# A change to a kernel

A Trainium2 kernel in raw Bass. Each change is traced through the code before it is run; then its result is given, and at the end why.

## The inputs

From the reference program:

~~~python
kernel_name = 'mk_gnn_preln_d2_gnn_r8_a77a34'
~~~

The reference program's inputs, by name, type and shape:

~~~text
x: float32 [12500, 64]
src: int32 [412500]
dst: int32 [412500]
edge_attr_16: float32 [412500, 16]
L0_gnn_W: float32 [64, 64]
L0_gnn_b: float32 [64]
L1_gnn_W_l: float32 [64, 64]
L1_gnn_b_l: float32 [64]
L1_gnn_W_r: float32 [64, 64]
L1_gnn_b_r: float32 [64]
L1_gnn_W_e: float32 [16, 64]
L1_gnn_att: float32 [4, 16]
L1_gnn_bias: float32 [64]
L1_gnn_gamma: float32 [64]
L1_gnn_beta: float32 [64]
~~~

## The kernel

This version passes the check below. Parts that the changes do not touch are left out, as marked.

~~~python
import concourse.bass as bass
from concourse import mybir
from contextlib import ExitStack
F32 = mybir.dt.float32
BF16 = mybir.dt.bfloat16
I32 = mybir.dt.int32
I16 = mybir.dt.int16
ALU = mybir.AluOpType
ACT = mybir.ActivationFunctionType
AX = mybir.AxisListType
ENG = mybir.EngineType
N = 12500
E = 412500
C = 64
H = 4
HC = C // H
ED = 16
T = 128
GT = 8
SLOTS = 4
GE = GT * T
BODIES = -(-E // (SLOTS * GE))
GROUPS = BODIES * SLOTS
BLK = -(-(GROUPS * GT) // T)
TILES = BLK * T
NP, NJ = 125, 100
JC = 4
CHUNKS = NJ // JC
NW = N + T
CD = C + H
BIG = 1.0e38
SLOPE = 0.2
LN_EPS = 1e-5
BN_EPS = 1e-5
DEN_EPS = 1e-16
PARTS = 5
JP = NJ // PARTS
JE = 10
ENDS = NJ // JE
REAL = -(-E // T)
FG = 2 * SLOTS
K = 29
DW = 6
PIECES = [range(k, min(k + 5, K)) for k in range(0, K, 5)]
HI = -(-N // T)
FAST = -(-REAL // (FG * GT + K))
DENSE0 = FAST * FG * GT
DENSE = FAST * K
assert DENSE0 + DENSE <= TILES
def gnn_kernel(nc, x, src_cols, dst_rows, dst_cols, first_dst, last_dst, edge_rows, w0, b0, w_l, b_l, w_r, b_r, w_e,
               att, bias, gamma, beta, out):
    ctx = ExitStack()
    with ctx:
        def sb(name, shape, dt=F32):
            return ctx.enter_context(nc.sbuf_tensor(name, shape, dt))
        def pb(name, shape, dt=F32):
            return ctx.enter_context(nc.psum_tensor(name, shape, dt))
        def sem(name):
            return ctx.enter_context(nc.semaphore(name))
        def dram(name, shape, dt=F32):
            return nc.dram_tensor(name, shape, dt, kind="Internal").ap()
# ... lines 62 to 70 left out
        acc0 = arena[0:C, :]
# ... lines 72 to 74 left out
        cont = sb("cont", [CD, TILES], BF16)
        single_prev = sb("single_prev", [CD, TILES], BF16)
        wide = sb("wide", [CD, TILES], BF16)
        by_tiles = sb("by_tiles", [C + 1, TILES], BF16)
        place_row = by_tiles[GT * H:GT * H + 1, :].bitcast(I16)
# ... lines 80 to 83 left out
        RING = SLOTS * GT * C + 2 * GE + HI * 3 * C // 2
        assert RING >= sum(sizes.values())
        ring = sb("ring", [T, RING])
        offs, at = {}, 0
        for key, size in sizes.items():
            offs[key] = at
            at += size
        def piece(key):
            return ring[:, offs[key]:offs[key] + sizes[key]]
        gbuf = piece("g").rearrange("p (s t c) -> p s t c", s=SLOTS, t=GT)
# ... lines 94 to 112 left out
        before = sb("before", [H, GT])
        beforex = sb("beforex", [H, GT * H])
        keep = sb("keep", [CD, 2, 2, GT])
# ... lines 116 to 120 left out
        counts = hs_all[:, 0:T * HI // 2].bitcast(BF16)
        counts_w = hs_all[:, 0:T * HI // 2]
        lo_hot = hs_all[:, T * HI // 2:T * HI // 2 + T].bitcast(BF16).rearrange("p (b l) -> p b l", b=2)
        key_hot = small[:, :].bitcast(BF16).rearrange("p (b k) -> p b k", b=2)
# ... lines 125 to 134 left out
        zero1 = sb("zero1", [T, 1])
# ... lines 136 to 167 left out
        mean = sb("mean", [NP, NJ])
        rstd = sb("rstd", [NP, NJ])
        stat = sb("stat", [NP, 3, C])
        pa = sb("pa", [T, BLK])
        jb = sb("jb", [T, BLK])
        ps_g = pb("ps_g", [T, 2, GT * C])
        ps_s = pb("ps_s", [T, 2, GE])
        ps_x = pb("ps_x", [T, 2, 512])
        ps_e = ps_x[:, 0, :]
        built_to = [ps_x[:, :, 0:DW * HI // 2], ps_g[:, :, 0:DW * HI // 2]]
        dense_ps = ps_g[:, 0, 0:3 * C].rearrange("p (k c) -> p k c", k=3)
        dense_t = ps_g[:, 1, 0:T]
        rows_to = ps_g[:, 0, :]
        ext_ps = ps_g[:, 1, 0:GT * H]
        resc_ps = ps_g[0:CD, 1, T:T + GT]
        lt_ps = ps_e[0:GT * H, 0:T]
        tails_ps = ps_e[0:H, 2 * T:2 * T + GT]
        hist_ps = ps_e[0:GT * H, 3 * T:3 * T + 1]
        def blocks(ap):
            return ap.rearrange("p (b e) -> p b e", e=T)
# ... lines 188 to 210 left out
        def acc_to(c):
            return ps_s[0:NP, c % 2, GE // 2:GE // 2 + JC * C]
# ... lines 213 to 231 left out
        dstf_set, loc_set, start_set, flags_set = sem("dstf_set"), sem("loc_set"), sem("start_set"), sem("flags_set")
# ... lines 233 to 241 left out
        slot_free = sem("slot_free")
        oh_set = [sem("oh_set0"), sem("oh_set1")]
        summed = [sem("summed0"), sem("summed1")]
        lastsum_set, prior_set, joined_set, firsts_sb, firsts_set, acc_set = (
            [sem(f"{n}{k}") for k in range(2)] for n in
            ("lastsum_set", "prior_set", "joined_set", "firsts_sb", "firsts_set", "acc_set"))
        keep_set, drop_set = [sem("keep_set0"), sem("keep_set1")], [sem("drop_set0"), sem("drop_set1")]
        xsum_set, stage_in, split_a, split_v, acc_zero = (
            sem("xsum_set"), sem("stage_in"), sem("split_a"), sem("split_v"), sem("acc_zero"))
        src_in, low_set, keys_set, hot_set, built, zeroed, added = (
            sem("src_in"), sem("low_set"), sem("keys_set"), sem("hot_set"), sem("built"), sem("zeroed"), sem("added"))
        dense_made, part_set, half_set, dsum_set, dsum_t, dense_set = (
            sem("dense_made"), sem("part_set"), sem("half_set"), sem("dsum_set"), sem("dsum_t"), sem("dense_set"))
        gather_done, dense_done, ones_row = sem("gather_done"), sem("dense_done"), sem("ones_row")
        acc_t, x1_set, cent1_set, sq1_set = sem("acc_t"), sem("x1_set"), sem("cent1_set"), sem("sq1_set")
        h1_t, h1t_set, lr_ps, parts_set, rest_set, xl_kept, xr_kept = (
            sem("h1_t"), sem("h1t_set"), sem("lr_ps"), sem("parts_set"), sem("rest_set"), sem("xl_kept"), sem("xr_kept"))
        lr_out = [sem("lr_out0"), sem("lr_out1")]
        xrw_in = [sem(f"xrw_in{s}") for s in range(SLOTS)]
        edge_in = [sem(f"edge_in{s}") for s in range(SLOTS)]
# ... lines 262 to 272 left out
        N_CONST = 14
        N_W = 10 + GT
        COUNTS = -(-(NJ + 1) // GT)
        def wait(eng, s, value):
            if not isinstance(value, int) or value > 0:
                eng.wait_ge(s, value)
        def each_body(eng, body):
            body(0)
            with eng.Fori(1, BODIES - 1) as i:
                body(i)
            body(BODIES - 1)
        def behind(i, s, lag):
            g = i * SLOTS + s - lag
            if isinstance(i, int) and not 0 <= g < GROUPS:
                return None
            return g, (s - lag) % SLOTS, i + (s - lag) // SLOTS
        def chunks_of(q):
            return range(q * JP // JC, (q + 1) * JP // JC) if 0 <= q < PARTS else ()
        def in_registers(engine, row, start, count, largest):
            return nc.values_load_multi_w_load_instructions(
                row[0:1, bass.ds(start, count)], engines=[engine], min_val=0, max_val=largest,
                skip_runtime_bounds_check_because="dst holds node numbers, and the flag bounds the rest")[1]
        def tile_bases(engine, g):
            return in_registers(engine, base_row, g * GT, GT, N)
        def either(eng, engine, fast, general):
            eng.wait_ge(flags_set, 1)
            allowed = nc.values_load_multi_w_load_instructions(
                flag_i[0:1, 0:1], engines=[engine], min_val=0, max_val=1,
                skip_runtime_bounds_check_because="the flag is 0 or 1")[1][0]
            with eng.If(allowed == 1):
                fast()
            with eng.Else():
                general()
        def fast_bodies(eng, body):
            body(0)
            with eng.Fori(1, FAST - 1) as i:
                body(i)
            body(FAST - 1)
        def before_group(i, s):
            return None if isinstance(i, int) and i * FG + s == 0 else i * FG + s - 1
        def rounds(i, s):
            return i * (FG // SLOTS) + s // SLOTS + 1
        block = ctx.enter_context(nc.Block())
        @block.sync
        def _(sp):
# ... lines 318 to 322 left out
            def layer0(i):
                for s in range(SLOTS):
                    wait(sp, gathered[0][s], i * (16 * GT))
                    sp.dma_start(idx[:, s, :], src_cols[:, bass.ds((i * SLOTS + s) * GT, GT)]).then_inc(idx_in[0][s], 16)
            layer0(0)
            for q in range(PARTS):
# ... lines 329 to 335 left out
            sp.wait_ge(xsum_set, 1)
            sp.dma_start(stage[:, 0:HI - 1, :], agg_table[0:(HI - 1) * T, :].rearrange("(h l) c -> l h c", l=T)).then_inc(stage_in, 16)
            sp.dma_start(stage[0:N - (HI - 1) * T, HI - 1, :], agg_table[(HI - 1) * T:N, :]).then_inc(stage_in, 16)
            def fast0(i):
                for s in range(SLOTS if isinstance(i, int) and i == 0 else 0, FG):
                    wait(sp, gathered[0][s % SLOTS], (rounds(i, s) - 1) * (16 * GT))
                    sp.dma_start(idx[:, s % SLOTS, :], src_cols[:, bass.ds((i * FG + s) * GT, GT)]).then_inc(idx_in[0][s % SLOTS], 16)
                    if s == SLOTS:
                        wait(sp, keys_set, i)
                        sp.dma_start(src_d[:], src_cols[:, bass.ds(DENSE0 + i * K, K)]).then_inc(src_in, 16)
            def general0():
                with sp.Fori(1, BODIES - 1) as i:
                    layer0(i)
                layer0(BODIES - 1)
# ... lines 350 to 408 left out
            def gather(layer, n, s, rnd, table, ready, used):
                wait(pool, used, n - SLOTS + 1)
                pool.wait_ge(idx_in[layer][s], 16 * rnd)
                pool.wait_ge(*ready)
                pool.sem_inc(slot_free, 1)
                for t in range(GT):
                    g.indirect_dma_start(out=gbuf[:, s, t, :], out_offset=None, in_=table,
                                         in_offset=bass.IndirectOffsetOnAxis(ap=idx[:, s, t:t + 1], axis=0)
                                         ).then_inc(gathered[layer][s], 16)
            def gather0(n, s, rnd):
                gather(0, n, s, rnd, agg_table, (table_out, 16 * PARTS), summed[0])
# ... lines 420 to 428 left out
        def _(dve):
            v = nc.vector
            steps = [0]
            def link(ins):
                steps[0] += 1
                ins.then_inc(v_step, 1)
                dve.wait_ge(v_step, steps[0])
# ... lines 436 to 471 left out
            def count(k):
                n = min(GT, NJ + 1 - k * GT)
                at = slice(k * GT, k * GT + n)
                dve.wait_ge(found_in[k % 2], sum(16 * min(GT, NJ + 1 - r * GT) for r in range(k % 2, k + 1, 2)))
                wait(dve, counted, k)
                link(v.tensor_tensor(less[:, 0:n, :], found[:, k % 2, 0:n, :],
                                     node_f[:, at].unsqueeze(2).to_broadcast([NP, n, T]), ALU.is_lt))
                v.tensor_reduce(below[:, at], less[:, 0:n, :], AX.X, ALU.add).then_inc(counted, 1)
# ... lines 480 to 504 left out
            v.tensor_tensor(blocks(loc_b), blocks(dst_f), base.unsqueeze(2).to_broadcast([T, BLK, T]),
                            ALU.subtract).then_inc(loc_set, 1)
            v.memset(blocks(start_b)[:, :, 0:1], 0.0)
            link(v.tensor_tensor(blocks(start_b)[:, :, 1:T], blocks(dst_f)[:, :, 1:T], blocks(dst_f)[:, :, 0:T - 1],
# ... lines 509 to 536 left out
            link(v.tensor_scalar(equal_all[0:H, :], equal_all[0:H, :], 2 * BIG, -BIG, ALU.mult, ALU.add))
            v.tensor_tensor(chain, cont[0:H, :], equal_all[0:H, :], ALU.min).then_inc(flags_set, 1)
            for k in range(9, COUNTS):
                count(k)
            dve.wait_ge(counted, COUNTS)
            link(v.scalar_tensor_tensor(below[:], rowblk[:], float(T), below[:], ALU.mult, ALU.add))
            v.tensor_tensor(dinv[:], below[:, 1:NJ + 1], below[:, 0:NJ], ALU.subtract).then_inc(deg_set, 1)
            dve.wait_ge(root_set, 1)
            link(v.reciprocal(dinv[:], dinv[:]))
# ... lines 546 to 553 left out
            link(v.tensor_tensor(xs3, xs3, hs3, ALU.add))
            v.memset(stage[:, HI - 1, :], 0.0).then_inc(xsum_set, 1)
            dve.wait_ge(flags_set, 1)
            dve.wait_ge(loc_out, 16)
            dve.wait_ge(start_out, 16 * H)
            def onehot(layer, g, b):
                wait(dve, summed[layer], g - 1)
                v.tensor_tensor(oh[:, b, :, 0:T - 1], loc[:, bass.ds(g * GT, GT)].unsqueeze(2).to_broadcast([T, GT, T - 1]),
                                iota_b[:, 0:T - 1].unsqueeze(1).to_broadcast([T, GT, T - 1]), ALU.is_equal)
                v.tensor_copy(oh[:, b, :, T - 1], lastm[:, bass.ds(g * GT, GT)]).then_inc(oh_set[layer], 1)
            def windows(b, rows):
                return ps_s[0:rows, b, :].rearrange("p (t n) -> p t n", n=T)
            def carry_lasts(layer, w, b, rows):
                dve.wait_ge(summed[layer], w + 1)
                v.tensor_copy(lastsum[0:rows, b, 1:GT + 1], windows(b, rows)[:, :, T - 1])
                v.tensor_copy(lastsum[0:rows, b, 0:1], lastsum[0:rows, 1 - b, GT:GT + 1]).then_inc(lastsum_set[layer], 1)
            def carry_wide(layer, w, b, rows):
                dve.wait_ge(lastsum_set[layer], w + 1)
                v.tensor_tensor(windows(b, rows)[:, :, T - 1], windows(b, rows)[:, :, T - 1], wide[0:rows, bass.ds(w * GT, GT)],
                                ALU.mult).then_inc(firsts_set[layer], 1)
            def carry_drop(layer, w, b, rows):
                dve.wait_ge(drop_set[layer], w + 1)
                dve.wait_ge(lastsum_set[layer], w + 1)
                v.tensor_tensor(joined[0:rows, :], keep[0:rows, b, 1, :], lastsum[0:rows, b, 0:GT],
                                ALU.mult).then_inc(prior_set[layer], 1)
            def carry_own(layer, w, b, rows):
                dve.wait_ge(prior_set[layer], w + 1)
                v.tensor_tensor(joined[0:rows, :], joined[0:rows, :], windows(b, rows)[:, :, 0], ALU.add).then_inc(joined_set[layer], 1)
            def carry_scan(layer, w, b, rows):
                dve.wait_ge(joined_set[layer], w + 1)
                wait(dve, firsts_sb[layer], w)
                v.tensor_tensor_scan(firsts[0:rows, b, :], keep[0:rows, b, 0, :], joined[0:rows, :],
                                     firsts[0:rows, 1 - b, GT - 1:GT], ALU.mult, ALU.add).then_inc(firsts_sb[layer], 1)
            def carry_firsts(layer, w, b, rows):
                dve.wait_ge(firsts_sb[layer], w + 1)
                v.tensor_copy(windows(b, rows)[:, :, 0], firsts[0:rows, b, :]).then_inc(firsts_set[layer], 1)
            def carry0(w, b):
                at = bass.ds(w * GT, GT)
                v.scalar_tensor_tensor(keep[0:C, b, 0, :], cont[0:C, at], 0.0, single_prev[0:C, at],
                                       ALU.is_gt, ALU.mult).then_inc(keep_set[0], 1)
                carry_lasts(0, w, b, C)
                dve.wait_ge(keep_set[0], w + 1)
                v.scalar_tensor_tensor(keep[0:C, b, 1, :], cont[0:C, at], 0.0, keep[0:C, b, 0, :],
                                       ALU.is_gt, ALU.subtract).then_inc(drop_set[0], 1)
                carry_wide(0, w, b, C)
                carry_drop(0, w, b, C)
                carry_own(0, w, b, C)
                carry_scan(0, w, b, C)
                carry_firsts(0, w, b, C)
            def split_table():
                for h in range(2):
                    at = slice(h * HI // 2, (h + 1) * HI // 2)
                    dve.wait_ge(split_a, h + 1)
                    v.tensor_tensor(stage[:, at], stage[:, at], table3[:, at, 0, :], ALU.subtract).then_inc(split_v, 1)
                for h in range(2):
                    at = slice(h * HI // 2, (h + 1) * HI // 2)
                    dve.wait_ge(split_a, h + 3)
                    dve.wait_ge(split_v, h + 1)
                    v.tensor_tensor(table3[:, at, 2, :], stage[:, at], table3[:, at, 1, :], ALU.subtract).then_inc(split_v, 1)
            def keys(i):
                dve.wait_ge(src_in, 16 * (i + 1))
                v.tensor_scalar(lo_i[:], src_d[:], T - 1, None, ALU.bitwise_and).then_inc(low_set, 1)
                v.tensor_scalar(hi_i[:], src_d[:], T.bit_length() - 1, None, ALU.arith_shift_right).then_inc(low_set, 1)
                dve.wait_ge(low_set, 2 * i + 2)
                v.tensor_copy(lo_f[:], lo_i[:])
                v.scalar_tensor_tensor(key_f[:], loc[:, bass.ds(DENSE0 + i * K, K)], float(HI), hi_i[:],
                                       ALU.mult, ALU.add).then_inc(keys_set, 1)
                dve.wait_ge(keys_set, i + 1)
            def hot(i, k):
                wait(dve, built, i * K + k - (1 if k > 0 else 0))
                v.tensor_scalar(lo_hot[:, k % 2, :], iota_b[:], lo_f[:, k:k + 1], None, ALU.is_equal)
                v.tensor_scalar(key_hot[:, k % 2, :], iota_k[:], key_f[:, k:k + 1], None, ALU.is_equal).then_inc(hot_set, 1)
            def add_counts(i, k, place):
                to = counts[:, bass.ds(place, DW * HI)].rearrange("p (h e) -> p h e", h=2)
                dve.wait_ge(zeroed, 2 * i + 2)
                dve.wait_ge(built, i * K + k + 1)
                wait(dve, added, i * K + k)
                v.tensor_tensor(to, to, built_to[k % 2], ALU.add).then_inc(added, 1)
            def dense_rows(i):
                dve.wait_ge(part_set, i + 1)
                v.tensor_tensor(part3, dense_ps[:, 1, :], part3, ALU.add).then_inc(half_set, 1)
                dve.wait_ge(half_set, i + 1)
                wait(dve, dsum_t, i)
                v.tensor_tensor(dsum[:, C:2 * C], dense_ps[:, 0, :], part3, ALU.add).then_inc(dsum_set, 1)
            def dense_add(i):
                first = in_registers(ENG.DVE, base_row, DENSE0 + i * K, 1, N)[0]
                to = acc0b[:, bass.ds(first, T)]
                dve.wait_ge(acc_zero, 1)
                wait(dve, dense_set, i)
                dve.wait_ge(dsum_t, i + 1)
                v.tensor_tensor(to, to, dense_t[C:2 * C, :], ALU.add).then_inc(dense_set, 1)
            def fast0(i):
                first, last = (isinstance(i, int) and i == at for at in (0, FAST - 1))
                for s in range(FG):
                    onehot(0, i * FG + s, s % 2)
                    w = before_group(i, s)
                    if w is not None:
                        carry0(w, (s - 1) % 2)
                    if s == 0:
                        if first:
                            split_table()
                            keys(0)
                        else:
                            dense_rows(i - 1)
                    if s < len(PIECES):
                        piece = PIECES[s]
                        places = in_registers(ENG.DVE, place_row, i * K + piece[0], len(piece), (T - DW) * HI)
                        for k in piece:
                            hot(i, k)
                            if k == 1 and not first:
                                dense_add(i - 1)
                            if k > piece[0]:
                                add_counts(i, k - 1, places[k - 1 - piece[0]])
                        add_counts(i, piece[-1], places[-1])
                    elif s == len(PIECES) and not last:
                        keys(i + 1)
            def fast_loop():
                fast_bodies(dve, fast0)
                carry0(FAST * FG - 1, 1)
                dense_rows(FAST - 1)
                dense_add(FAST - 1)
                dve.wait_ge(dense_set, FAST)
                dve.sem_inc(dense_done, 1)
            def layer0(i, s):
                n, w = behind(i, s, 0), behind(i, s, 1)
                if n is not None:
                    onehot(0, n[0], s % 2)
                if w is not None:
                    carry0(w[0], w[1] % 2)
            def general_loop():
                each_body(dve, lambda i: [layer0(i, s) for s in range(SLOTS)])
                layer0(BODIES, 0)
                dve.sem_inc(dense_done, 1)
            either(dve, ENG.DVE, fast_loop, general_loop)
            dve.wait_ge(gather_done, 1)
            v.memset(h_turn[C:C + 1], 1.0).then_inc(ones_row, 1)
            def add_sums(q):
                for c in chunks_of(q):
                    dve.wait_ge(acc_t, c + 1)
                    for k in range(JC):
                        j = c * JC + k
                        last = v.scalar_tensor_tensor(xs3[:, j, :], acc_to(c)[:, k * C:(k + 1) * C], dinv[:, j:j + 1],
                                                      xs3[:, j, :], ALU.mult, ALU.add)
                    last.then_inc(x1_set, 1)
            def centre(q):
                at = slice(q * JP, (q + 1) * JP)
                dve.wait_ge(x1_set, (q + 1) * JP // JC)
                link(v.tensor_reduce(mean[:, at], xs3[:, at, :], AX.X, ALU.add))
                link(v.tensor_scalar(mean[:, at], mean[:, at], 1.0 / C, None, ALU.mult))
                v.tensor_tensor(hs3[:, at, :], xs3[:, at, :], mean[:, at].unsqueeze(2).to_broadcast([NP, JP, C]),
                                ALU.subtract).then_inc(cent1_set, 1)
            def variance(q):
                at = slice(q * JP, (q + 1) * JP)
                dve.wait_ge(sq1_set, q + 1)
                link(v.tensor_reduce(rstd[:, at], squares1[:, q % 2], AX.X, ALU.add))
                v.tensor_scalar(rstd[:, at], rstd[:, at], 1.0 / C, None, ALU.mult).then_inc(var_set, 1)
            def normed(q):
                at = slice(q * JP, (q + 1) * JP)
                dve.wait_ge(std_set, q + 2)
                link(v.reciprocal(rstd[:, at], rstd[:, at]))
                dve.wait_ge(cent1_set, q + 1)
                v.scalar_tensor_tensor(hs3[:, at, :], hs3[:, at, :], 0.0, rstd[:, at].unsqueeze(2).to_broadcast([NP, JP, C]),
                                       ALU.max, ALU.mult).then_inc(h_set, 1)
            def split_xr(c):
                b = c % 2
                xr_ps = ps_g[0:NP, b, :].rearrange("p (j k) -> p j k", j=JC)[:, :, C:2 * C]
                dve.wait_ge(parts_set, 3 * c + 2)
                v.tensor_tensor(xr_rest[:, b], xr_ps, xr_parts[:, b, :, 0, :], ALU.subtract).then_inc(rest_set, 1)
                dve.wait_ge(parts_set, 3 * c + 3)
                dve.wait_ge(rest_set, c + 1)
                v.tensor_tensor(xr_parts[:, b, :, 2, :], xr_rest[:, b], xr_parts[:, b, :, 1, :],
                                ALU.subtract).then_inc(xr_kept, 1)
            for q in range(PARTS + 2):
                if q < PARTS:
# ... lines 728 to 736 left out
            def one_hot_t(n, s, rnd):
                dve.wait_ge(edge_in[s], 48 * (rnd + 1))
                wait(dve, g_made, n - 1)
                v.tensor_scalar(oht[:, s % 2, :], locr[:, s, :], part_f[:, 0:1], None, ALU.is_equal).then_inc(oht_set, 1)
# ... lines 741 to 743 left out
            def layer1(i, s):
# ... lines 745 to 764 left out
                if z is not None:
                    at = bass.ds(z * GT, GT)
                    dve.wait_ge(ext_made, 2 * z + 2)
                    wait(dve, summed[1], z - 1)
                    v.tensor_tensor(keep[:, zb, 0, :], resc_ps, single_prev[:, at], ALU.mult).then_inc(keep_set[1], 1)
                    w8 = ext_ps.rearrange("p (t h) -> p t h", t=GT)
                    v.tensor_copy(msg[:, zb, :, C:CD], w8)
                    dve.wait_ge(keep_set[1], z + 1)
                    v.tensor_tensor(keep[:, zb, 1, :], resc_ps, keep[:, zb, 0, :], ALU.subtract).then_inc(drop_set[1], 1)
                    v.tensor_tensor(msg[:, zb, :, 0:C].rearrange("p t (h c) -> p t h c", h=H),
                                    gbuf[:, zs].rearrange("p t (h c) -> p t h c", h=H),
# ... lines 776 to 821 left out
                if y is not None:
                    dve.wait_ge(segmax_set, y + 1)
                    v.tensor_tensor(diff[:, T:T + 1], hist[:], segmax[:, 0:1], ALU.subtract)
                    v.tensor_tensor(diff[:, 0:T], lt_ps, segmax[:], ALU.subtract).then_inc(diff_set, 1)
                if n is not None:
                    dve.wait_ge(prod_set, n + 1)
# ... lines 828 to 831 left out
            def num(c):
                return ps_s[0:NP, c % 2, :].rearrange("p (k e) -> p k e", k=2)[:, :, 0:JE // 2 * CD].rearrange(
                    "p k (j d) -> p k j d", d=CD)
            def rden_of(c):
                return rden[:, c % 2].rearrange("p (k j) h -> p k j h", k=2)
# ... lines 837 to 855 left out
            def sum_squares(q):
                dve.wait_ge(sq_set, q + 1)
                v.tensor_reduce(sq_sum[:, q, :], sq[:, q % 2, :].rearrange("p (j c) -> p c j", c=C), AX.X,
                                ALU.add).then_inc(sqsum_set, 1)
            for q in range(PARTS):
                at = slice(q * JP, (q + 1) * JP)
                v.tensor_tensor(y3[:, at, :], y3[:, at, :], stat[:, 0, :].unsqueeze(1).to_broadcast([NP, JP, C]),
                                ALU.subtract).then_inc(cent_set, 1)
                if q > 0:
                    sum_squares(q - 1)
            sum_squares(PARTS - 1)
            dve.wait_ge(sqsum_ps, 1)
            v.tensor_scalar(stat[:, 2, :], ps_g[0:NP, 1, 0:C], 1.0 / N, None, ALU.mult).then_inc(var_set, 1)
            dve.wait_ge(std_set, PARTS + 2)
            link(v.reciprocal(stat[:, 2, :], stat[:, 2, :]))
            link(v.tensor_tensor(stat[:, 2, :], stat[:, 2, :], gam_s[:], ALU.mult))
            def finish(q):
                at = slice(q * JP, (q + 1) * JP)
                dve.wait_ge(gelu_set, q + 1)
                v.tensor_tensor(hs3[:, at, :], y3[:, at, :], xs3[:, at, :], ALU.add).then_inc(y_done, 1)
# ... lines 876 to 883 left out
        def _(act):
# ... lines 885 to 890 left out
            for to, vec in ((b0_s, b0), (bias_s, bias), (gam_s, gamma), (bet_s, beta)):
                act.dma_start(to[:], vec.partition_broadcast(NP)).then_inc(w_in, 16)
            act.dma_start(att_s[:], att.rearrange("h c -> (h c)").partition_broadcast(T)).then_inc(w_in, 16)
            act.wait_ge(consts_set, N_CONST)
# ... lines 895 to 899 left out
            for c in range(CHUNKS):
                act.wait_ge(h_t, c + 1)
                wait(act, lin_ps, c - 1)
                a.activation(h_turn[0:C, c % 2].rearrange("p k q -> p (k q)"), ps_s[0:C, c % 2, 0:JC * NP],
                             ACT.Copy).then_inc(ht_set, 1)
                if c > 0:
                    act.wait_ge(lin_ps, c)
                    a.activation(hs[:, (c - 1) * JC * C:c * JC * C], ps_g[0:NP, (c - 1) % 2, 0:JC * C], ACT.Copy).then_inc(lin_kept, 1)
            act.wait_ge(lin_ps, CHUNKS)
            a.activation(hs[:, (CHUNKS - 1) * JC * C:], ps_g[0:NP, (CHUNKS - 1) % 2, 0:JC * C], ACT.Copy).then_inc(lin_kept, 1)
            act.wait_ge(deg_set, 1)
            a.activation(dinv[:], dinv[:], ACT.Sqrt, bias=ones[0:NP, 0:1]).then_inc(root_set, 1)
            def keep_sums(layer, w, b, rows, acc):
                bases = tile_bases(ENG.Activation, w)
                act.wait_ge(firsts_set[layer], 2 * w + 2)
                for t in range(GT):
                    wait(act, acc_set[layer], w * GT + t)
                    act.wait_ge(flags_set, 1)
                    a.activation(acc[:, bass.ds(bases[t], T)], ps_s[0:rows, b, t * T:(t + 1) * T],
                                 ACT.Copy).then_inc(acc_set[layer], 1)
            act.wait_ge(flags_set, 1)
            a.activation(arena[:, :], zero1[:, 0:1].to_broadcast([T, NW]), ACT.Copy).then_inc(acc_zero, 1)
            act.wait_ge(acc_zero, 1)
            def split_table():
                act.wait_ge(stage_in, 32)
                act.wait_ge(loc_out, 16)
                act.wait_ge(start_out, 16 * H)
                for k in range(2):
                    for h in range(2):
                        at = slice(h * HI // 2, (h + 1) * HI // 2)
                        wait(act, split_v, h + 1 if k == 1 else 0)
                        a.activation(table3[:, at, k, :], stage[:, at], ACT.Copy).then_inc(split_a, 1)
            def clear(h):
                half = slice(h * T * HI // 4, (h + 1) * T * HI // 4)
                a.activation(counts_w[:, half], zero1[:, 0:1].to_broadcast([T, T * HI // 4]), ACT.Copy).then_inc(zeroed, 1)
            def dense_part(i):
                act.wait_ge(dense_made, i + 1)
                wait(act, dsum_t, i)
                a.activation(part3, dense_ps[:, 2, :], ACT.Copy).then_inc(part_set, 1)
            def fast0(i):
                first = isinstance(i, int) and i == 0
                for s in range(FG):
                    if s == 0:
                        if first:
                            split_table()
                            act.wait_ge(split_v, 4)
                        else:
                            dense_part(i - 1)
                        clear(0)
                    w = before_group(i, s)
                    if w is not None:
                        keep_sums(0, w, (s - 1) % 2, C, acc0)
                    if s == 0:
                        clear(1)
            def fast_loop():
                fast_bodies(act, fast0)
                keep_sums(0, FAST * FG - 1, 1, C, acc0)
                dense_part(FAST - 1)
                act.wait_ge(acc_set[0], FAST * FG * GT)
                act.sem_inc(gather_done, 1)
            def layer0(i, s):
                w = behind(i, s, 1)
                if w is not None:
                    keep_sums(0, w[0], w[1] % 2, C, acc0)
            def general_loop():
                each_body(act, lambda i: [layer0(i, s) for s in range(SLOTS)])
                layer0(BODIES, 0)
                act.wait_ge(acc_set[0], GROUPS * GT)
                act.sem_inc(gather_done, 1)
            either(act, ENG.Activation, fast_loop, general_loop)
            def square(q):
                act.wait_ge(cent1_set, q + 1)
                wait(act, var_set, q)
                a.activation(squares1[:, q % 2].rearrange("p j c -> p (j c)"), hs[:, q * JP * C:(q + 1) * JP * C],
                             ACT.Square).then_inc(sq1_set, 1)
            def root(q):
                at = slice(q * JP, (q + 1) * JP)
                act.wait_ge(var_set, q + 2)
                a.activation(rstd[:, at], rstd[:, at], ACT.Sqrt, bias=eps_ln[:, 0:1]).then_inc(std_set, 1)
            def turned(c):
                act.wait_ge(h1_t, c + 1)
                wait(act, lr_ps, c - 1)
                a.activation(h_turn[0:C, c % 2].rearrange("p k q -> p (k q)"), ps_s[0:C, c % 2, 0:JC * NP],
                             ACT.Copy).then_inc(h1t_set, 1)
            def split(c):
                b = c % 2
                rows = ps_g[0:NP, b, :].rearrange("p (j k) -> p j k", j=JC)
                act.wait_ge(lr_ps, c + 1)
                wait(act, lr_out[b], 32 * (c // 2))
                a.activation(lr_keep[:, b], rows[:, :, 0:C], ACT.Copy).then_inc(xl_kept, 1)
                a.activation(xr_parts[:, b, :, 0, :], rows[:, :, C:2 * C], ACT.Copy).then_inc(parts_set, 2)
                act.wait_ge(rest_set, c + 1)
                a.activation(xr_parts[:, b, :, 1, :], xr_rest[:, b], ACT.Copy).then_inc(parts_set, 1)
            for q in range(PARTS + 2):
                if q < PARTS:
# ... lines 995 to 1002 left out
            def layer1(i, s):
                y, w = behind(i, s, 1), behind(i, s, 3)
                if w is not None:
                    keep_sums(1, w[0], w[1] % 2, CD, acc1)
                if y is not None:
                    y = y[0]
                    act.wait_ge(diff_set, y + 1)
                    wait(act, ext_made, 2 * y)
                    a.activation(expt[:], diff[:], ACT.Exp).then_inc(exp_set, 1)
# ... lines 1012 to 1025 left out
        def _(pe):
# ... lines 1027 to 1029 left out
            for k in range(BLK):
                m.matmul(ps_g[0:NP, 0, 0:NJ + 1], in_b[:, k, :], jlt[:, k, :], start=(k == 0), stop=False)
                last = m.matmul(ps_g[0:NP, 0, 0:NJ + 1], ge_b[:, k, 0:NP], ones_b[:, 0:NJ + 1], start=False, stop=(k == BLK - 1))
            last.then_inc(rows_ps, 1)
            def turn_rows(c, to):
                for k in range(JC):
                    last = m.transpose(ps_s[0:C, c % 2, k * NP:(k + 1) * NP], hs3[:, c * JC + k, :], ident[0:NP, 0:NP])
                last.then_inc(to, 1)
            pe.wait_ge(rows_set, 1)
            pe.wait_ge(h_set, 1)
            for c in range(CHUNKS + 1):
# ... lines 1041 to 1043 left out
                if c > 0:
# ... lines 1045 to 1047 left out
                    for k in range(JC):
                        last = m.matmul(ps_g[0:NP, d % 2, k * C:(k + 1) * C], h_turn[0:C, d % 2, k, :], w0_s[:], start=True, stop=True)
                    last.then_inc(lin_ps, 1)
            def sums(layer, g, b, rows, rows_of):
                pe.wait_ge(oh_set[layer], g + 1)
                wait(pe, acc_set[layer], (g - 1) * GT)
                for t in range(GT):
                    last = m.matmul(ps_s[0:rows, b, t * T:(t + 1) * T], rows_of(t), oh[:, b, t, :], start=True, stop=True)
                last.then_inc(summed[layer], 1)
            def layer0(i, s):
                pe.wait_ge(gathered[0][s], 16 * GT * (i + 1))
                sums(0, i * SLOTS + s, s % 2, C, lambda t: gbuf[:, s, t, :])
            def build(i, k):
                pe.wait_ge(hot_set, i * K + k + 1)
                wait(pe, added, i * K + k - (1 if k > 0 else 0))
                if k == 1:
                    wait(pe, dense_set, i)
                for h in range(2):
                    last = m.matmul(built_to[k % 2][:, h, :], lo_hot[:, k % 2, :],
                                    key_hot[:, k % 2, h * DW * HI // 2:(h + 1) * DW * HI // 2], start=True, stop=True)
                last.then_inc(built, 1)
            def dense(i, part):
                by_hi = counts.rearrange("p (d h) -> p h d", h=HI)
                pe.wait_ge(added, i * K + K)
                for h in range(part * HI // 2, (part + 1) * HI // 2):
                    last = m.matmul(dense_ps.rearrange("p k c -> p (k c)"), by_hi[:, h, :], table3[:, h].rearrange("p k c -> p (k c)"),
                                    start=(h == 0), stop=(h == HI - 1))
                if part == 1:
                    last.then_inc(dense_made, 1)
            def dense_turn(i):
                pe.wait_ge(consts_f, 1)
                pe.wait_ge(dsum_set, i + 1)
                m.transpose(dense_t, dsum[:], ident[:]).then_inc(dsum_t, 1)
            def fast0(i):
                first = isinstance(i, int) and i == 0
                for s in range(FG):
                    pe.wait_ge(gathered[0][s % SLOTS], 16 * GT * rounds(i, s))
                    sums(0, i * FG + s, s % 2, C, lambda t: gbuf[:, s % SLOTS, t, :])
                    if s == 0 and not first:
                        dense_turn(i - 1)
                    if s < len(PIECES):
                        for k in PIECES[s]:
                            build(i, k)
                    else:
                        dense(i, s - len(PIECES))
            def fast_loop():
                fast_bodies(pe, fast0)
                dense_turn(FAST - 1)
            either(pe, ENG.PE, fast_loop, lambda: each_body(pe, lambda i: [layer0(i, s) for s in range(SLOTS)]))
            pe.wait_ge(gather_done, 1)
            pe.wait_ge(dense_done, 1)
            def product(d):
                pe.wait_ge(h1t_set, d + 1)
                wait(pe, xl_kept, d - 1)
                wait(pe, xr_kept, d - 1)
                for k in range(JC):
                    last = m.matmul(ps_g[0:NP, d % 2, k * 2 * C:(k + 1) * 2 * C], h_turn[:, d % 2, k, :], wlr[:], start=True, stop=True)
                last.then_inc(lr_ps, 1)
            pe.wait_ge(ones_row, 1)
            for q in range(PARTS + 2):
                for c in chunks_of(q):
                    wait(pe, x1_set, c - 1)
                    for k in range(JC):
                        last = m.matmul(acc_to(c)[:, k * C:(k + 1) * C], acc0_n[:, c * JC + k, :], ident2[:], start=True, stop=True)
                    last.then_inc(acc_t, 1)
                for c in chunks_of(q - 2):
                    pe.wait_ge(h_set, q)
# ... lines 1115 to 1121 left out
            def layer1(i, s):
# ... lines 1123 to 1129 left out
                if z is not None:
# ... lines 1131 to 1136 left out
                    pe.wait_ge(resc_set, z + 1)
                    m.matmul(resc_ps, by_chan[:], resc[:], start=True, stop=True).then_inc(ext_made, 1)
                if n is not None:
                    n = n[0]
# ... lines 1141 to 1144 left out
                if y is not None:
                    pe.wait_ge(consts_f, 1)
                    pe.wait_ge(tails_set, y + 1)
                    m.matmul(tails_ps, by_head[:], tails[:], start=True, stop=True).then_inc(tails_made, 1)
                if n is not None:
                    pe.wait_ge(consts_f, 1)
                    pe.wait_ge(oht_set, n + 1)
                    pe.wait_ge(xrw_in[s], 16 * GT * (i + 1))
                    for t in range(GT):
                        for k in range(3):
                            last = m.matmul(rows_to[:, t * C:(t + 1) * C], oht[:, s % 2, t * T:(t + 1) * T], xrw[:, s, t, k, :],
                                            start=False, stop=(t == GT - 1 and k == 2))
                    last.then_inc(g_made, 1)
                if y is not None:
                    pe.wait_ge(consts_f, 1)
                    pe.wait_ge(beforex_set, y + 1)
                    m.matmul(hist_ps, beforex[:], ones[0:H, 0:1], start=True, stop=True).then_inc(hist_made, 1)
                if z is not None:
                    pe.wait_ge(msg_set, z + 1)
# ... lines 1164 to 1168 left out
            for c in range(ENDS + 1):
                if c < ENDS:
                    wait(pe, y_set, c - 1)
                    for k in range(JE):
                        at = k // (JE // 2) * (GE // 2) + k % (JE // 2) * CD
                        last = m.transpose(ps_s[0:NP, c % 2, at:at + CD], acc1_n[:, c * JE + k, :], ident[0:CD, 0:CD])
                    last.then_inc(num_t, 1)
                if c > 0:
                    pe.wait_ge(y_set, c)
# ... lines 1178 to 1181 left out
            for q in range(PARTS):
                last = m.matmul(ps_g[0:NP, 1, 0:C], ones[0:NP, 0:NP], sq_sum[:, q, :], start=(q == 0), stop=(q == PARTS - 1))
            last.then_inc(sqsum_ps, 1)
_INS = ["x", "src_cols", "dst_rows", "dst_cols", "first_dst", "last_dst", "edge_rows", "L0_gnn_W", "L0_gnn_b", "L1_gnn_W_l",
        "L1_gnn_b_l", "L1_gnn_W_r", "L1_gnn_b_r", "L1_gnn_W_e", "L1_gnn_att", "L1_gnn_bias", "L1_gnn_gamma", "L1_gnn_beta"]
def lay_out(inputs):
    import numpy as _np
    def tiles(a, pad):
        padded = _np.full((TILES * T,) + a.shape[1:], pad, a.dtype)
        padded[:E] = a
        return padded.reshape((TILES, T) + a.shape[1:])
# ... lines 1193 to 1200 left out
def kernel(**inputs):
# ... lines 1202 to 1207 left out
    for name in _INS:
        a = laid[name]
        arrays[f"in_{name}_dram"] = a
        args.append(nc.dram_tensor(f"in_{name}_dram", a.shape, _mybir.dt.from_np(a.dtype), kind="ExternalInput").ap())
    args.append(nc.dram_tensor("out_dram", (N, C), F32, kind="ExternalOutput").ap())
# ... lines 1213 to 1216 left out
~~~

## The check

Each version is built for the chip and then run in the instruction-level simulator with its race detector on. The run must end, and the outputs must be finite and agree with the reference within bounds. A version can fail by a data race, a semaphore race, a deadlock, NaN or inf, wrong values, a read of memory that it has not written, or a refusal by the build. The simulator fills memory that was never written with NaN and refuses most reads of bytes that still belong to an earlier tile.

## Change 1, to the kernel above

~~~diff
--- before.py
+++ after.py
@@ -174,7 +174,7 @@
         ps_s = pb("ps_s", [T, 2, GE])
         ps_x = pb("ps_x", [T, 2, 512])
         ps_e = ps_x[:, 0, :]
-        built_to = [ps_x[:, :, 0:DW * HI // 2], ps_g[:, :, 0:DW * HI // 2]]
+        built_to = [ps_x, ps_g]
         dense_ps = ps_g[:, 0, 0:3 * C].rearrange("p (k c) -> p k c", k=3)
         dense_t = ps_g[:, 1, 0:T]
         rows_to = ps_g[:, 0, :]
@@ -248,8 +248,8 @@
         keep_set, drop_set = [sem("keep_set0"), sem("keep_set1")], [sem("drop_set0"), sem("drop_set1")]
         xsum_set, stage_in, split_a, split_v, acc_zero = (
             sem("xsum_set"), sem("stage_in"), sem("split_a"), sem("split_v"), sem("acc_zero"))
-        src_in, low_set, keys_set, hot_set, built, zeroed, added = (
-            sem("src_in"), sem("low_set"), sem("keys_set"), sem("hot_set"), sem("built"), sem("zeroed"), sem("added"))
+        src_in, low_set, keys_set, hot_set, built, zeroed, added, kept = (
+            sem("src_in"), sem("low_set"), sem("keys_set"), sem("hot_set"), sem("built"), sem("zeroed"), sem("added"), sem("kept"))
         dense_made, part_set, half_set, dsum_set, dsum_t, dense_set = (
             sem("dense_made"), sem("part_set"), sem("half_set"), sem("dsum_set"), sem("dsum_t"), sem("dense_set"))
         gather_done, dense_done, ones_row = sem("gather_done"), sem("dense_done"), sem("ones_row")
@@ -589,17 +589,18 @@
                 v.tensor_copy(windows(b, rows)[:, :, 0], firsts[0:rows, b, :]).then_inc(firsts_set[layer], 1)
             def carry0(w, b):
                 at = bass.ds(w * GT, GT)
-                v.scalar_tensor_tensor(keep[0:C, b, 0, :], cont[0:C, at], 0.0, single_prev[0:C, at],
-                                       ALU.is_gt, ALU.mult).then_inc(keep_set[0], 1)
-                carry_lasts(0, w, b, C)
-                dve.wait_ge(keep_set[0], w + 1)
-                v.scalar_tensor_tensor(keep[0:C, b, 1, :], cont[0:C, at], 0.0, keep[0:C, b, 0, :],
-                                       ALU.is_gt, ALU.subtract).then_inc(drop_set[0], 1)
-                carry_wide(0, w, b, C)
-                carry_drop(0, w, b, C)
-                carry_own(0, w, b, C)
-                carry_scan(0, w, b, C)
-                carry_firsts(0, w, b, C)
+                def step1():
+                    v.scalar_tensor_tensor(keep[0:C, b, 0, :], cont[0:C, at], 0.0, single_prev[0:C, at],
+                                           ALU.is_gt, ALU.mult).then_inc(keep_set[0], 1)
+                    carry_lasts(0, w, b, C)
+                    dve.wait_ge(keep_set[0], w + 1)
+                    v.scalar_tensor_tensor(keep[0:C, b, 1, :], cont[0:C, at], 0.0, keep[0:C, b, 0, :],
+                                           ALU.is_gt, ALU.subtract).then_inc(drop_set[0], 1)
+                def step2():
+                    carry_wide(0, w, b, C)
+                    carry_drop(0, w, b, C)
+                return [step1, step2, lambda: carry_own(0, w, b, C), lambda: carry_scan(0, w, b, C),
+                        lambda: carry_firsts(0, w, b, C)]
             def split_table():
                 for h in range(2):
                     at = slice(h * HI // 2, (h + 1) * HI // 2)
@@ -623,12 +624,14 @@
                 wait(dve, built, i * K + k - (1 if k > 0 else 0))
                 v.tensor_scalar(lo_hot[:, k % 2, :], iota_b[:], lo_f[:, k:k + 1], None, ALU.is_equal)
                 v.tensor_scalar(key_hot[:, k % 2, :], iota_k[:], key_f[:, k:k + 1], None, ALU.is_equal).then_inc(hot_set, 1)
-            def add_counts(i, k, place):
-                to = counts[:, bass.ds(place, DW * HI)].rearrange("p (h e) -> p h e", h=2)
-                dve.wait_ge(zeroed, 2 * i + 2)
+            def add_first(i, k, place):
+                to = counts[:, bass.ds(place, HI)]
+                if k == 0:
+                    dve.wait_ge(zeroed, i + 1)
                 dve.wait_ge(built, i * K + k + 1)
+                wait(dve, kept, i * K + k)
                 wait(dve, added, i * K + k)
-                v.tensor_tensor(to, to, built_to[k % 2], ALU.add).then_inc(added, 1)
+                v.tensor_tensor(to, to, built_to[k % 2][:, 0, 0:HI], ALU.add).then_inc(added, 1)
             def dense_rows(i):
                 dve.wait_ge(part_set, i + 1)
                 v.tensor_tensor(part3, dense_ps[:, 1, :], part3, ALU.add).then_inc(half_set, 1)
@@ -647,29 +650,32 @@
                 for s in range(FG):
                     onehot(0, i * FG + s, s % 2)
                     w = before_group(i, s)
-                    if w is not None:
-                        carry0(w, (s - 1) % 2)
+                    steps = carry0(w, (s - 1) % 2) if w is not None else [lambda: None] * 5
                     if s == 0:
                         if first:
                             split_table()
                             keys(0)
                         else:
                             dense_rows(i - 1)
-                    if s < len(PIECES):
-                        piece = PIECES[s]
+                    piece = PIECES[s] if s < len(PIECES) else ()
+                    if piece:
                         places = in_registers(ENG.DVE, place_row, i * K + piece[0], len(piece), (T - DW) * HI)
-                        for k in piece:
-                            hot(i, k)
-                            if k == 1 and not first:
-                                dense_add(i - 1)
-                            if k > piece[0]:
-                                add_counts(i, k - 1, places[k - 1 - piece[0]])
-                        add_counts(i, piece[-1], places[-1])
+                    for r, step in enumerate(steps):
+                        step()
+                        if r < len(piece):
+                            hot(i, piece[r])
+                            if r > 0:
+                                if piece[r] == 1 and not first:
+                                    dense_add(i - 1)
+                                add_first(i, piece[r - 1], places[r - 1])
+                    if piece:
+                        add_first(i, piece[-1], places[-1])
                     elif s == len(PIECES) and not last:
                         keys(i + 1)
             def fast_loop():
                 fast_bodies(dve, fast0)
-                carry0(FAST * FG - 1, 1)
+                for step in carry0(FAST * FG - 1, 1):
+                    step()
                 dense_rows(FAST - 1)
                 dense_add(FAST - 1)
                 dve.wait_ge(dense_set, FAST)
@@ -679,7 +685,8 @@
                 if n is not None:
                     onehot(0, n[0], s % 2)
                 if w is not None:
-                    carry0(w[0], w[1] % 2)
+                    for step in carry0(w[0], w[1] % 2):
+                        step()
             def general_loop():
                 each_body(dve, lambda i: [layer0(i, s) for s in range(SLOTS)])
                 layer0(BODIES, 0)
@@ -909,10 +916,11 @@
             a.activation(hs[:, (CHUNKS - 1) * JC * C:], ps_g[0:NP, (CHUNKS - 1) % 2, 0:JC * C], ACT.Copy).then_inc(lin_kept, 1)
             act.wait_ge(deg_set, 1)
             a.activation(dinv[:], dinv[:], ACT.Sqrt, bias=ones[0:NP, 0:1]).then_inc(root_set, 1)
-            def keep_sums(layer, w, b, rows, acc):
-                bases = tile_bases(ENG.Activation, w)
+            def keep_sums(layer, w, b, rows, acc, tiles=range(GT), bases=None):
+                if bases is None:
+                    bases = tile_bases(ENG.Activation, w)
                 act.wait_ge(firsts_set[layer], 2 * w + 2)
-                for t in range(GT):
+                for t in tiles:
                     wait(act, acc_set[layer], w * GT + t)
                     act.wait_ge(flags_set, 1)
                     a.activation(acc[:, bass.ds(bases[t], T)], ps_s[0:rows, b, t * T:(t + 1) * T],
@@ -929,9 +937,16 @@
                         at = slice(h * HI // 2, (h + 1) * HI // 2)
                         wait(act, split_v, h + 1 if k == 1 else 0)
                         a.activation(table3[:, at, k, :], stage[:, at], ACT.Copy).then_inc(split_a, 1)
-            def clear(h):
-                half = slice(h * T * HI // 4, (h + 1) * T * HI // 4)
-                a.activation(counts_w[:, half], zero1[:, 0:1].to_broadcast([T, T * HI // 4]), ACT.Copy).then_inc(zeroed, 1)
+            def clear():
+                a.activation(counts_w, zero1[:, 0:1].to_broadcast([T, T * HI // 2]), ACT.Copy).then_inc(zeroed, 1)
+            def keep_counts(i, k, place):
+                if k == 0:
+                    act.wait_ge(zeroed, i + 1)
+                wait(act, kept, i * K + k)
+                act.wait_ge(built, i * K + k + 1)
+                act.wait_ge(flags_set, 1)
+                a.activation(counts[:, bass.ds(place + HI, (DW - 1) * HI)], built_to[k % 2][:, 1, 0:(DW - 1) * HI],
+                             ACT.Copy).then_inc(kept, 1)
             def dense_part(i):
                 act.wait_ge(dense_made, i + 1)
                 wait(act, dsum_t, i)
@@ -945,12 +960,18 @@
                             act.wait_ge(split_v, 4)
                         else:
                             dense_part(i - 1)
-                        clear(0)
+                        clear()
                     w = before_group(i, s)
+                    piece = PIECES[s] if s < len(PIECES) else ()
+                    if piece:
+                        places = in_registers(ENG.Activation, place_row, i * K + piece[0], len(piece), (T - DW) * HI)
                     if w is not None:
-                        keep_sums(0, w, (s - 1) % 2, C, acc0)
-                    if s == 0:
-                        clear(1)
+                        bases = tile_bases(ENG.Activation, w)
+                    for r in range(GT // 2 + 1):
+                        if r < len(piece):
+                            keep_counts(i, piece[r], places[r])
+                        if w is not None and r < GT // 2:
+                            keep_sums(0, w, (s - 1) % 2, C, acc0, range(2 * r, 2 * r + 2), bases)
             def fast_loop():
                 fast_bodies(act, fast0)
                 keep_sums(0, FAST * FG - 1, 1, C, acc0)
@@ -1059,21 +1080,21 @@
                 sums(0, i * SLOTS + s, s % 2, C, lambda t: gbuf[:, s, t, :])
             def build(i, k):
                 pe.wait_ge(hot_set, i * K + k + 1)
-                wait(pe, added, i * K + k - (1 if k > 0 else 0))
+                for s in (added, kept):
+                    wait(pe, s, i * K + k - (1 if k > 0 else 0))
                 if k == 1:
                     wait(pe, dense_set, i)
-                for h in range(2):
-                    last = m.matmul(built_to[k % 2][:, h, :], lo_hot[:, k % 2, :],
-                                    key_hot[:, k % 2, h * DW * HI // 2:(h + 1) * DW * HI // 2], start=True, stop=True)
-                last.then_inc(built, 1)
-            def dense(i, part):
+                m.matmul(built_to[k % 2][:, 0, 0:HI], lo_hot[:, k % 2, :], key_hot[:, k % 2, 0:HI], start=True, stop=True)
+                m.matmul(built_to[k % 2][:, 1, 0:(DW - 1) * HI], lo_hot[:, k % 2, :], key_hot[:, k % 2, HI:DW * HI],
+                         start=True, stop=True).then_inc(built, 1)
+            def dense(i):
                 by_hi = counts.rearrange("p (d h) -> p h d", h=HI)
                 pe.wait_ge(added, i * K + K)
-                for h in range(part * HI // 2, (part + 1) * HI // 2):
+                pe.wait_ge(kept, i * K + K)
+                for h in range(HI):
                     last = m.matmul(dense_ps.rearrange("p k c -> p (k c)"), by_hi[:, h, :], table3[:, h].rearrange("p k c -> p (k c)"),
                                     start=(h == 0), stop=(h == HI - 1))
-                if part == 1:
-                    last.then_inc(dense_made, 1)
+                last.then_inc(dense_made, 1)
             def dense_turn(i):
                 pe.wait_ge(consts_f, 1)
                 pe.wait_ge(dsum_set, i + 1)
@@ -1088,8 +1109,8 @@
                     if s < len(PIECES):
                         for k in PIECES[s]:
                             build(i, k)
-                    else:
-                        dense(i, s - len(PIECES))
+                    elif s == len(PIECES):
+                        dense(i)
             def fast_loop():
                 fast_bodies(pe, fast0)
                 dense_turn(FAST - 1)
~~~

### Trace

1. The diff, hunk by hunk:
 - `built_to` becomes the whole of `ps_x` and `ps_g`, two banks each.
 - A semaphore `kept` is added.
 - `carry0` returns five steps instead of issuing everything.
 - `add_counts` becomes `add_first`: DVE adds only `HI` columns from bank 0 of the pair.
 - DVE `fast0` interleaves the carry steps with `hot`, `dense_add` and `add_first`; `fast_loop` and `layer0` run all five steps.
 - `keep_sums` takes `tiles` and `bases`.
 - `clear` becomes one write of `counts_w`, and the new ACT `keep_counts` copies `(DW - 1) * HI` columns into `counts`.
 - ACT `fast0` interleaves `keep_counts` with pairs of `keep_sums` tiles.
 - PE `build` splits its columns 98 and 490 and waits on `kept`; `dense` runs whole at s = 6.

2. Sizes. HI = ceil(12500/128) = 98. DW*HI = 588, split into 98 and 490 fp32 columns, and 490 is at most 512, so each matmul stays in one bank. REAL = 3223, FAST = ceil(3223/93) = 35, and `PIECES` is 0-4, 5-9, ..., 25-28. `ps_x` and `ps_g` are [128, 2, 512] fp32, so index 0 and index 1 are different banks. An ACT read of PSUM with a bf16 write to SBUF is legal, as is the DVE add.

3. Do DVE and ACT meet in one PSUM bank? The Trainium skill's PSUM page counts two engines in one bank and quadrant as a collision, reads included. `add_first` reads index 0 and `keep_counts` reads index 1, for every k. For odd k the pair is `ps_g`, where `dense_rows` reads index 0 and `dense_add` reads `dense_t` in index 1. `build(i, 1)` waits `dense_set >= i`, which comes after both. ACT's k = 1 copy needs `built >= i*K + 2`, so it follows too. The banks are kept apart.

4. Does PE overwrite a pair still being read? `build(i, k)` waits both `added` and `kept` at i*K+k-1, so the readers of build k-2, the previous user of that pair, are done. For k = 0 the wait is i*K, everything of the previous body. `dense(i)` waits i*K+29 on both before it writes `ps_g` index 0. That closes reuse.

5. Does the ACT copy race with the DVE add in `counts`? Copy k writes [p+98, p+588) and add k touches [p, p+98): disjoint. Add k+1 may touch copy k's range, and its wait `kept >= i*K + k + 1` orders it. Copy k+1 starts at p'+98; with sorted destinations p' >= p, it is clear of add k. Copy overwriting is sound if column group 0 is the tile's first destination; the lines that compute `place_row` are left out, so this stays at what the carry code suggests.

6. Clearing. `clear()` increments `zeroed` once per body, and both k = 0 users wait `zeroed >= i + 1`. Later k follow through `added` and `kept`. For i > 0 the clear follows `dense_part(i - 1)`, which waits `dense_made >= i`, so PE has finished reading `counts`. All waits were rescaled from 2 per body to 1.

7. Progress for i = 0, s = 0. `before_group` gives None, so the DVE steps are empty and ACT's loop over r runs only copies 0 to 4. Build 0 and build 1 need nothing from `added` or `kept`. DVE does hot 0, hot 1, add 0, hot 2, add 1 (`kept >= 1`), and so on to add 4 (`kept >= 4`). ACT supplies copies 0 to 4 without waiting on any carry. The round completes with `added` = 5 and `kept` = 5.

8. Progress for i = 0, s = 1, w = 0, piece 5-9. ACT issue order from the loop:
 - r = 0: `keep_counts(0, 5)`, then `keep_sums` on tiles 0 and 1, whose first wait is `act.wait_ge(firsts_set[layer], 2 * w + 2)`, here `firsts_set[0] >= 2`.
 - r = 1: `keep_counts(0, 6)`, then tiles 2 and 3.
 Copy 6 therefore sits behind `firsts_set[0] >= 2` in ACT's stream.

9. Who raises `firsts_set[0]` to 2? `carry_wide` in step2 gives 1, and `carry_firsts`, the fifth step, gives the second. DVE order:
 - r = 0: step1 (lastsum, keep, drop), hot 5 (`built >= 4`).
 - r = 1: step2, `firsts_set` = 1; hot 6 (`built >= 5`); add 5, needing `built >= 6`, `kept >= 5`: met.
 - r = 2: `carry_own`; hot 7 (`built >= 6`); add 6, needing `built >= 7`, `kept >= 6`: copy 5 is done, so met. `added` = 7.
 - r = 3: `carry_scan`; hot 8 (`built >= 7`); add 7, needing `built >= 8` and `kept >= 7`.
 - r = 4: `carry_firsts`, then hot 9 and add 8.

10. Can add 7 pass? Build 7 waits `hot_set >= 8`, `added >= 6`, `kept >= 6`; all are met, so `built` reaches 8. `wait(dve, kept, i * K + k)` is `kept >= 7`, which requires copies 0 to 6. Copy 6 is not issued until ACT passes `firsts_set[0] >= 2`. That value needs `carry_firsts`, which DVE issues only at r = 4, after add 7. Each engine waits on the other.

11. Could another increment free either side? `kept` rises only in `keep_counts` on ACT. `firsts_set[0]` rises only in `carry_wide` and `carry_firsts` on DVE, and the next group's `carry_wide` lies later in the same DVE stream. PE supplies only `built` and `summed`. Waits stand in each engine's own in-order stream, so a later copy cannot overtake ACT's wait. Nothing breaks the cycle, and timing plays no part. Build 8 needs only `added >= 7` and `kept >= 7`, so PE stops there as well.

12. Is this branch run? `either` picks `fast` when `flag_i` is 1; its computation is left out. The general branch has no `keep_counts` and runs all five carry steps at once, so it would not stall. The expected data (mean degree 33, about 109 nodes up to the last dense tile of a body, under the limit of T - DW = 122) fit the fast path's visible bounds.

13. Weighing. PSUM banks, the `counts` ranges and clearing are ordered. The cycle in steps 8 to 10 is met at the first body's second group on every schedule of the fast path: ACT at `firsts_set[0] >= 2`, DVE at `kept >= 7`. The expected failure is a hang, with the unseen flag as the main doubt.

Verdict before the run: it deadlocks (chance of passing: 4 in 100).

### Result

The version deadlocked.

~~~text
DeadlockException: Deadlock detected!
simulate(): machine quiescent with 9 timeline(s) still parked — deadlock:
  Core 0: ACT waits for DVE, DVE waits for ACT.
  The program has branches, so an instruction said to be still to come may never run.
  Core 0: ACT is stuck at I-7139 (EventSemaphore, just before kernel.py:926): firsts_set0 (Sem161) is 1 and must be >= 2. DVE I-3346 (TensorCopy, kernel.py:589) would add 1, but comes 3 instructions after I-3339, where DVE is stuck; 70 more instructions would add to it.
  Core 0: DVE is stuck at I-3339 (EventSemaphore, just before kernel.py:634): kept (Sem181) is 6 and must be >= 7. ACT I-7161 (Activation, kernel.py:948) would add 1, but comes 8 instructions after I-7139, where ACT is stuck; 80 more instructions would add to it.
  Core 0: PL is stuck at I-1751 (EventSemaphore, just before kernel.py:415): summed0 (Sem151) is 2 and must be >= 3. PE I-13033 (Matmult, kernel.py:1076) would add 1, but comes 13 instructions after I-13016, where PE is stuck; 33 more instructions would add to it.
  Core 0: SP is stuck at I-15577 (FusedRegOps, just before kernel.py:342): gathered0_2 (Sem142) is 128 and must be >= 256. PL I-1755 (DMACopy, kernel.py:415) would add 16, but comes 3 instructions after I-1751, where PL is stuck; 63 more instructions would add to it.
  Core 0: PE is stuck at I-13016 (Matmult, kernel.py:1087): kept (Sem181) is 6 and must be >= 7. ACT I-7161 (Activation, kernel.py:948) would add 1, but comes 8 instructions after I-7139, where ACT is st
~~~

## Trying a fix

Step 10 found this cycle: ACT, stuck with `firsts_set0` at 1 below 2, and DVE, stuck with `kept` at 6 below 7. PE, PL and SP queue behind it; PE's line is cut. Copy 6 must precede ACT's first `keep_sums`.

~~~diff
--- before.py
+++ after.py
@@ -971,6 +971,6 @@
                         if r < len(piece):
                             keep_counts(i, piece[r], places[r])
-                        if w is not None and r < GT // 2:
-                            keep_sums(0, w, (s - 1) % 2, C, acc0, range(2 * r, 2 * r + 2), bases)
+                        if w is not None and r > 0:
+                            keep_sums(0, w, (s - 1) % 2, C, acc0, range(2 * r - 2, 2 * r), bases)
             def fast_loop():
                 fast_bodies(act, fast0)
~~~

Two copies now precede ACT's first `firsts_set` wait. Before `carry_firsts`, DVE needs only a piece's first two copies, so it gets through; later adds follow it. Rounds 1 to 4 still cover tiles 0 to 7 in order. PE's `sums` needs only the tiles that ACT's preceding stage kept. The remaining risk is what the deadlock hid: a race or wrong counts through `place_row`, whose lines are left out. A pass is likely. Chance of passing: 87 in 100.

The patched version passed the check.

The pass confirms that the cycle is gone on the fast path, with the outputs in agreement; the patched version was not run on a chip. The patch cures the fault: only the ACT issue order changes, and no wait is loosened. In a piece of five, each pair of `keep_sums` tiles now follows one copy more than before; the interleaving stays. ACT's order was not the only place to mend, so copy 6 did not have to precede the first `keep_sums`: by the printed waits, issuing DVE's third add of a piece after `carry_firsts` would also break this cycle. That was not run.

## Why change 1 failed

The deciding rule is in the code: each engine's stream has its wait ahead of the increment that the other needs. Before the change, DVE issued all of `carry0` before any add of the group, and no add waited for ACT's copies. A chip would hang too, because the Trainium skill's architecture overview gives each engine its own instruction stream, joined only through semaphores. That was not run.

The trace in hindsight. Steps 8 to 10 decided it, and they hold. Step 11's claim that PE stops at build 8 also matches the message. Two of its details are too narrow: PE also raises `dense_made` and `dsum_t`, which neither stuck wait needs, and build 8 also waits for `hot_set >= 9`, which hot 8 meets.

The result settles step 12's doubt about `flag_i`: the fast branch ran, since `keep_counts` exists only there. Step 12 had rested on left-out lines and an estimate of 109 nodes. Step 5's soundness of overwriting leaned on the unprinted computation of `place_row`; the failing run stops too early to test it, while the patched version keeps that copy and agrees with the reference on these inputs.

To carry over. When a change interleaves chains of work on several engines, write out each engine's issue order for a first, a middle and a last group. For each wait, check that the increment it needs is not issued behind a wait that, directly or through other engines, needs something the waiting engine issues later.
